# A change to a kernel

A Trainium2 kernel in raw Bass. Each change is traced through the code before it is run; then its result is given, and at the end why.

## The inputs

The reference program's inputs, by name, type and shape:

~~~text
L0_attn_x: float32 [8, 512, 128]
L0_attn_Wq: float32 [128, 128]
L0_attn_Wk: float32 [128, 128]
L0_attn_Wv: float32 [128, 128]
L0_ffn_Wqkv: float32 [6, 128, 3072]
L0_ffn_q_scale: float32 [6, 64]
L0_ffn_k_scale: float32 [6, 64]
L0_ffn_Wo: float32 [6, 1024, 128]
L0_ffn_ln_g: float32 [6, 128]
L0_ffn_ln_b: float32 [6, 128]
L0_ffn_W1: float32 [6, 128, 682]
L0_ffn_b1: float32 [6, 682]
L0_ffn_W2: float32 [6, 341, 128]
L0_ffn_b2: float32 [6, 128]
~~~

## The kernel

This version passes the check below. Parts that the changes do not touch are left out, as marked.

~~~python
from contextlib import ExitStack
import numpy as np
import concourse.bass as bass
from concourse import mybir
F32 = mybir.dt.float32
BF16 = mybir.dt.bfloat16
I32 = mybir.dt.int32
ALU = mybir.AluOpType
ACT = mybir.ActivationFunctionType
AX = mybir.AxisListType
P = 128
B, N, C = 8, 512, 128
T = N // P
EPS = 1e-5
GH, GD = 16, 8
# ... lines 16 to 23 left out
        self.sem, self.per = sem, per
    def at(self, batch, n):
        assert 1 <= n <= self.per
        return batch * self.per + self.per + n
    def before(self, batch):
        return batch * self.per + self.per
def rsqrt(eng, y, x, t, magic, steps, batch, n):
    eng.scalar_tensor_tensor(y.bitcast(I32), x.bitcast(I32), -0.5, magic, ALU.mult, ALU.add).then_inc(steps.sem, 1)
    for i in range(3):
        eng.wait_ge(steps.sem, steps.at(batch, n + 3 * i + 1))
        eng.tensor_tensor(t, y, x, ALU.mult).then_inc(steps.sem, 1)
        eng.wait_ge(steps.sem, steps.at(batch, n + 3 * i + 2))
        eng.scalar_tensor_tensor(t, t, -0.5, y, ALU.mult, ALU.mult).then_inc(steps.sem, 1)
        eng.wait_ge(steps.sem, steps.at(batch, n + 3 * i + 3))
        eng.scalar_tensor_tensor(y, t, 1.5, y, ALU.add, ALU.mult).then_inc(steps.sem, 1)
    eng.wait_ge(steps.sem, steps.at(batch, n + RSQRT_LINKS))
# ... lines 40 to 44 left out
        self.sem, self.per = sem, per
    def at(self, batch, n):
        assert 1 <= n <= self.per and batch >= 0
        return batch * self.per + n
# ... lines 49 to 51 left out
def global_attention_part(nc, x_dram, w_dram, rope_dram, ident_dram, X, sum_dram, parts_dram, maxes_dram, d):
    with ExitStack() as ctx:
        sb = lambda n, s, d=F32: ctx.enter_context(nc.sbuf_tensor(n, s, d))
        ps = lambda n, s, d=F32: ctx.enter_context(nc.psum_tensor(n, s, d))
        sem = lambda n: ctx.enter_context(nc.semaphore(n))
        tally = lambda n, per: Tally(sem("ga_" + n), per)
# ... lines 58 to 62 left out
        ident = sb("ga_ident", [P, P])
# ... lines 64 to 95 left out
        centre = sb("ga_centre", [P, P])
# ... lines 97 to 109 left out
        consts, va_set, ks_set = sem("ga_consts"), sem("ga_va_set"), sem("ga_ks_set")
# ... lines 111 to 134 left out
        where = {}
# ... lines 136 to 140 left out
        def fold_views(layer, part):
            k, f = layer % 2, s_ps[:, 0:2] if layer < EARLY else f_ps[:, where["fold", layer, part]]
# ... lines 143 to 146 left out
        def _(sp):
# ... lines 148 to 151 left out
            sp.dma_start(ident[:], ident_dram).then_inc(ident_in, 16)
            sp.dma_start(w[:], w_dram).then_inc(consts, 16)
            sp.dma_start(rope[:], rope_dram).then_inc(consts, 16)
# ... lines 155 to 157 left out
            sp.dma_start(centre[:], d["centre"]).then_inc(vec_loaded, 16)
# ... lines 159 to 171 left out
            def stack(n, i):
# ... lines 173 to 177 left out
                dst = (qs, ks)[i]
                for z in range(2):
                    for j, term in enumerate(TERMS):
                        at = 64 * z + GD * j
                        src = parts_dram[n, :, i, term[i]].rearrange("(hp z d) n -> z d hp n", z=2, d=GD)
                        sp.dma_start(dst[at:at + GD, n % 3], src[z]).then_inc(stacked[n % 3].sem, 16)
# ... lines 184 to 188 left out
            def take_maxima(n, h):
# ... lines 190 to 192 left out
                src = maxes_dram[n, h].rearrange("c (hp z t) n -> z c hp (t n)", z=2, t=T)
                for z in range(2):
                    sp.dma_start(qs[64 * z + KROWS:64 * z + AROWS, n % 3, 4 * h:4 * h + 4], src[z]).then_inc(m_rows[h].sem, 16)
# ... lines 196 to 209 left out
        def _(pe):
            pe.wait_ge(ident_in, 16)
            ring = {"used": 0, "freed": [None, None]}
            def slot(name, freed_by, value):
                k = where[name] = ring["used"] % 2
                if ring["freed"][k] is not None:
                    last, count = ring["freed"][k]
                    pe.wait_ge(last.sem, count)
                ring["freed"][k] = (freed_by, value)
                ring["used"] += 1
                return k
            def turn_tokens(b):
                pe.wait_ge(normed.sem, normed.at(b, T))
                k = slot(("x", b), x_done, x_done.at(b, 1))
                for t in range(T):
                    last = pe.transpose(f_ps[:, k, 0, t * P:(t + 1) * P], xn[:, b % 4, t], ident[:])
                last.then_inc(lt_ready.sem, 1)
            def project(n, i):
                if n is None:
                    return
                if n == 0 and i == 0:
                    pe.wait_ge(consts, 32)
# ... lines 232 to 234 left out
                if z == 0:
                    slot(("proj", n, side), prod_done, prod_done.at(n, 2 * side + 2))
                pe.matmul(f_ps[:, where["proj", n, side], z, :], w[:, i, :], X[:, n, 1:1 + N], start=True, stop=True).then_inc(proj_ready.sem, 1)
            def values(n):
                if n is None:
                    return
                if n == 0:
                    pe.wait_ge(consts, 32)
                pe.wait_ge(x_done.sem, x_done.at(n, 1))
                k = slot(("v", n), v_ready, v_ready.at(n, 1))
# ... lines 245 to 247 left out
            def first(n, i):
# ... lines 249 to 253 left out
                k = slot(("first", n, i), max_done, max_done.at(n, i + 1))
# ... lines 255 to 258 left out
            def transposed_maxima(n, h):
# ... lines 260 to 262 left out
                k = slot(("maxima", n, h), neg_done, neg_done.at(n, h + 1))
                pe.matmul(f_ps[0:MH, k, 0, 0:P], mx[:, h].rearrange("p a z t -> p (a z t)"), ident[:], start=True, stop=True).then_inc(mt_ready.sem, 1)
# ... lines 265 to 278 left out
            def meet(n, q, half):
# ... lines 280 to 291 left out
                for c in range(4):
                    last = pe.matmul(pv_ps[32 * c:32 * c + 32, lo:lo + N // 2], va[:, n % 3, kt, 4 * j + c, :], pt[:, (QUADS * n + q) % 3, c, lo:lo + N // 2],
                                     start=(kt == 0 and half == 0), stop=(kt == T - 1), skip_group_check=True)
                if half:
                    last.then_inc(pv_done.sem, 1)
            def out(n, j):
# ... lines 298 to 300 left out
                k = slot(("out", n, j), out_steps, out_steps.at(n, 2 * j + 2))
                for t in range(T):
                    last = pe.transpose(f_ps[:, k, 0, t * P:(t + 1) * P], os[:, j % 2, t * P:(t + 1) * P], ident[:])
                last.then_inc(ot_ready.sem, 1)
            def fold(n, i):
# ... lines 306 to 311 left out
                if layer >= EARLY and part < 3:
                    slot(("fold", layer, kind), late_taken, late_taken.at(layer - EARLY, kind + 1))
                elif part < 3 and i:
                    pe.wait_ge(early_taken.sem, 3 * layer + part)
                f = s_ps[:, 0:2] if layer < EARLY else f_ps[:, where["fold", layer, kind]]
# ... lines 317 to 321 left out
                elif part == 2:
# ... lines 323 to 325 left out
                    pe.matmul(f[:, 0, :], centre[:], gained[:, 0:N], start=True, stop=True)
                    pe.matmul(f[:, 1, 0:2 * P], centre[:], gained[:, N:N + 2 * P], start=True, stop=True)
                else:
                    pe.matmul(f[:, 1, 2 * P:2 * P + 2 * NC_], ident[:], pvec[:, layer, 2:2 + 2 * NC_], start=True, stop=False, skip_group_check=True)
                    for c in range(2 * NC_):
                        last = pe.matmul(f[:, 1, 2 * P + c:2 * P + c + 1], raw_1[:, k, c, :], pvec[:, layer, 1:2], start=False, stop=True, skip_group_check=True)
# ... lines 332 to 361 left out
        def _(dve):
# ... lines 363 to 369 left out
            def normalise(g):
                lo, hi = (T * x for x in GROUPS_LN[g])
                dve.wait_ge(x_in[g], 16)
                for i in range(lo, hi):
                    last = dve.bn_stats(stats[:, i, :], xt[:, i // T, i % T, :])
                last.then_inc(ln_steps.sem, 1)
                dve.wait_ge(ln_steps.sem, ln_steps.at(g, 1))
                for i in range(lo, hi):
                    last = dve.bn_aggr(mv[:, i, :], stats[:, i, :])
                last.then_inc(ln_steps.sem, 1)
                dve.wait_ge(ln_steps.sem, ln_steps.at(g, 2))
                dve.tensor_scalar(var[:, lo:hi], mv[:, lo:hi, 1], EPS, None, ALU.add).then_inc(ln_steps.sem, 1)
                dve.wait_ge(ln_steps.sem, ln_steps.at(g, 3))
                rsqrt(dve, rstd[:, lo:hi], var[:, lo:hi], tmp[:, lo:hi], magic[:].to_broadcast([P, hi - lo]), ln_steps, g, 3)
# ... lines 384 to 388 left out
            def products(n, *tiles):
                if n is None:
                    return
                for i in tiles:
                    side, z = i // 2, i % 2
                    if n == 0 and i == 0:
                        dve.wait_ge(consts, 32)
                    dve.wait_ge(proj_ready.sem, proj_ready.at(n, i + 1))
                    if n and z == 0:
                        dve.wait_ge(full_ready.sem, full_ready.at(n - 1, 6 * side + 1))
                    dve.tensor_tensor(prod[:, i, :], f_ps[:, where["proj", n, side], z, :], rope[:, z, :], ALU.mult).then_inc(prod_done.sem, 1)
            def maxima(n, *pairs):
                if n is None:
                    return
                for i in pairs:
                    k, hp, t = where["first", n, i], i // T, i % T
# ... lines 405 to 408 left out
            def negate(n, h):
                if n is None:
                    return
                k = where["maxima", n, h]
# ... lines 413 to 416 left out
            def output(n, j):
                if n is None:
                    return
                k = where["out", n, j]
# ... lines 421 to 430 left out
                dve.tensor_tensor(y[:, n % 2, :, 32 * j:32 * j + 32].rearrange("p t (c d) -> p t c d", d=GD), o[:, :, :, 0:GD],
                                  rec[:].unsqueeze(3).to_broadcast([P, T, 4, GD]), ALU.mult).then_inc(out_steps.sem, 1)
# ... lines 433 to 440 left out
            def take_late(n, i):
# ... lines 442 to 450 left out
                dst, src = fold_views(layer, part)
                dve.tensor_copy(dst, src).then_inc(late_taken.sem, 1)
# ... lines 453 to 459 left out
            def body(x_0, x_1, x_2, x_3):
                products(x_0, 0, 1); maxima(x_2, 31); maxima(x_1, 0); negate(x_2, 1); maxima(x_1, 1); products(x_0, 2, 3)
# ... lines 462 to 468 left out
        def _(act):
# ... lines 470 to 474 left out
            act.wait_ge(consts, 32)
# ... lines 476 to 478 left out
            def copy_x(b):
                act.wait_ge(lt_ready.sem, lt_ready.at(b, 1))
                act.copy(X[:, b, 1:1 + N], f_ps[:, where["x", b], 0, :]).then_inc(x_done.sem, 1)
            copy_x(0)
            def copy_values(n):
                if n is None:
                    return
                k = where["v", n]
# ... lines 487 to 501 left out
            def take_early(n, i):
# ... lines 503 to 508 left out
                dst, src = fold_views(layer, part)
                act.copy(dst, src).then_inc(early_taken.sem, 1)
# ... lines 511 to 596 left out
                cut_maxima(x_2, 1); cut_sums(x_0, 0); cut_sums(x_0, 1); cut_maxima(x_1, 0); add_tokens(x_2)
            bodies(body)
LAYERS = 6
LH, LD = 16, 64
HALF = LD // 2
INNER = LH * LD
WIN = 32
NW = N // WIN
SPAN = 2 * WIN
HID = C * 4 * 2 // 3
CHUNKS = tuple((k, min(P, HID - k)) for k in range(0, HID, P))
NC_ = len(CHUNKS)
F1 = 2 * NC_ * P + 2 * NC_
NPRE = 2 + 2 * NC_
MASKED = -1e30
TINY = 1e-24
# ... lines 613 to 619 stand in the diff
def layers_part(nc, X, d):
    with ExitStack() as ctx:
        sb = lambda n, s, dt=F32: ctx.enter_context(nc.sbuf_tensor("ly_" + n, s, dt))
        ps = lambda n, s, dt=F32: ctx.enter_context(nc.psum_tensor("ly_" + n, s, dt))
        sem = lambda n: ctx.enter_context(nc.semaphore("ly_" + n))
        tally = lambda n, per: Tally(sem(n), per)
        wqk = sb("wqk", [P, UNITS, TILES, P])
        mvo = sb("mvo", [P, LH, P])
        w1c = sb("w1c", [P, F1])
        w2 = sb("w2", [P, NC_, P])
# ... lines 630 to 640 stand in the diff
        xs = sb("xs", [P, 2, WIN + N])
        prod = sb("prod", [P, TILES, 2, N])
        sq = sb("sq", [P, TILES, N])
        nsum = sb("nsum", [P, P])
        rn = sb("rn", [P, 2, NRN])
        rnx = sb("rnx", [P, 2, T, 4, HALF])
        qr = sb("qr", [P, 2, N])
        qp = sb("qp", [P, UNITS, 2, N])
        kr = sb("kr", [P, UNITS, 2, N])
        kbd = sb("kbd", [P, 2, 2, 2, WIN + N])
        sx = sb("sx", [P, 2, T, 4, SPAN])
        smax = sb("smax", [P, 2, T, 4])
        rsum = sb("rsum", [P, 2, T, 4])
        pt = sb("pt", [P, T, LH, 2, WIN])
# ... lines 655 to 661 stand in the diff
        nq_ps = ps("nq_ps", [P, N])
        sq_sums, rt = nq_ps[:, P:P + NRN], nq_ps[:, 272:272 + NRN]
        to_ps = ps("to_ps", [P, N])
        pair_ps = ps("pair_ps", [P, 2, 2, N])
        early, consts, xs_set, kbd_set = (sem(x) for x in ("early", "consts", "xs_set", "kbd_set"))
        wqk_loaded = [tally(f"wqk_loaded_{g}", 16) for g in range(UNITS)]
        mvo_loaded = tally("mvo_loaded", 16)
        up_loaded = tally("up_loaded", 32)
        xs_ready = tally("xs_ready", 2)
        proj_ready = tally("proj_ready", 16)
        sq_done = tally("sq_done", 16)
        sq_added = tally("sq_added", 2 * UNITS)
        prod_done = tally("prod_done", 16)
        rot_done = tally("rot_done", 4 * UNITS)
        qp_loaded = tally("qp_loaded", 16 * 4 * UNITS)
        ns_ready = tally("ns_ready", UNITS)
        ns_copied = tally("ns_copied", 1)
        ss_ready = tally("ss_ready", 1)
        steps = tally("steps", STEPS)
        rnx_done = tally("rnx_done", UNITS)
        spread_ready = tally("spread_ready", UNITS)
        keys_done = tally("keys_done", UNITS)
        kbd_loaded = [tally(f"kbd_loaded_{k}", 16 * 8 * UNITS // 2) for k in range(2)]
        s_ready = tally("s_ready", UNITS)
        s_masked = tally("s_masked", UNITS)
        s_scaled = tally("s_scaled", UNITS)
        s_max = tally("s_max", UNITS)
        s_less = tally("s_less", UNITS)
        p_exp = tally("p_exp", UNITS)
        p_sum = tally("p_sum", 2 * UNITS)
        p_ready = tally("p_ready", UNITS)
        pt_done = tally("pt_done", UNITS)
        xtr_ready = tally("xtr_ready", 1)
        xt_done = tally("xt_done", 1)
        u_ready = tally("u_ready", 2 * T)
        u_copied = tally("u_copied", 2 * T)
# ... lines 698 to 706 stand in the diff
        gate_done = tally("gate_done", NC_)
        hid_done = tally("hid_done", NC_)
        ffn_ready = tally("ffn_ready", 1)
        x2_done = tally("x2_done", 1)
        sums_in = [sem(f"sums_in_{k}") for k in range(2)]
        res_ready, res_done, res_stored = sem("res_ready"), sem("res_done"), sem("res_stored")
        block = ctx.enter_context(nc.Block())
        ITEMS = LAYERS * B
        known = lambda n: n if 0 <= n < ITEMS else None
        where = {}
        LAST = ITEMS - B
        half = B // 2
        sums = lambda b: wqk[:, b].rearrange("p t c -> p (t c)") if b < half else tables[:, b - half]
        def bodies(body):
            for i in range(-1, ITEMS + 6):
                body(i, known(i + 1), *(known(i - k) for k in range(7)))
        @block.sync
        def _(sp):
            def load_wqk(layer, g):
                sp.dma_start(wqk[:, g], d["wqk"][layer][:, g]).then_inc(wqk_loaded[g].sem, 16)
            def load_mvo(layer):
                sp.dma_start(mvo[:], d["mvo"][layer]).then_inc(mvo_loaded.sem, 16)
            def load_up(layer):
                sp.dma_start(w1c[:], d["w1c"][layer]).then_inc(up_loaded.sem, 16)
                sp.dma_start(w2[:], d["w2"][layer]).then_inc(up_loaded.sem, 16)
            load_wqk(0, 0)
            sp.dma_start(tables[:], d["rot"]).then_inc(early, 16)
            sp.dma_start(few[:], d["few"]).then_inc(early, 16)
            for dst, src in ((heads, d["heads"]), (ident, d["ident"])):
# ... lines 736 to 742 stand in the diff
            sp.wait_ge(kbd_set, 1)
            def queries(n, g):
                sp.wait_ge(rot_done.sem, rot_done.at(n, 4 * g + 2))
                if n:
                    sp.wait_ge(s_ready.sem, s_ready.at(n - 1, g + 1))
                for p in range(2):
                    for half in range(2):
                        sp.dma_start(qp[64 * half:64 * half + 64, g, p], qr[64 * p:64 * p + 64, half]).then_inc(qp_loaded.sem, 16)
            def keys(n, g):
                sp.wait_ge(keys_done.sem, keys_done.at(n, g + 1))
                if UNITS * n + g >= 2:
                    sp.wait_ge(s_ready.sem, UNITS * n + g - 1)
                for p in range(2):
                    for z in range(2):
                        for half in range(2):
                            src, dst = 64 * p + 32 * z, 64 * half + 32 * z
                            sp.dma_start(kbd[dst:dst + 32, g % 2, p, z, WIN:], kr[src:src + 32, g, half]).then_inc(kbd_loaded[g % 2].sem, 16)
            def next_wqk(n, g):
                if n % B == B - 1 and n + 1 < ITEMS:
                    sp.wait_ge(proj_ready.sem, proj_ready.at(n, TILES * g + TILES))
                    load_wqk(n // B + 1, g)
            def next_mvo(n):
                if n % B == B - 1 and n + 1 < ITEMS:
                    sp.wait_ge(att_ready.sem, att_ready.at(n, 1))
                    load_mvo(n // B + 1)
            def next_up(n):
                if n % B == B - 1 and n + 1 < ITEMS:
                    sp.wait_ge(ffn_ready.sem, ffn_ready.at(n, 1))
                    load_up(n // B + 1)
            def load_sums():
                sp.wait_ge(proj_ready.sem, proj_ready.at(ITEMS - 1, 16))
                sp.dma_start(wqk[:].rearrange("p b t c -> p (b t) c"), d["sum"][0:half].rearrange("b (t p) c -> p (b t) c", p=P)).then_inc(sums_in[0], 16)
                sp.wait_ge(prod_done.sem, prod_done.at(ITEMS - 1, 16))
# ... lines 776 to 779 left out
            def body(i, x_ahead, x_0, x_1, x_2, x_3, x_4, x_5, x_6):
# ... lines 781 to 783 left out
                if x_4 is not None: next_mvo(x_4)
# ... lines 785 to 793 left out
        def _(pe):
            ring = {"used": 0, "freed": [None, None], "to": None}
            def slot(name, freed_by, value):
                k = ring["used"] % 2
                if ring["freed"][k] is not None:
                    last, count = ring["freed"][k]
                    pe.wait_ge(last.sem, count)
                ring["freed"][k] = (freed_by, value)
                ring["used"] += 1
                where[name] = k
                return k
            def take_to(freed_by, value):
                if ring["to"] is not None:
                    last, count = ring["to"]
                    pe.wait_ge(last.sem, count)
                ring["to"] = (freed_by, value)
            def project(n, *tiles):
                for j in tiles:
                    g = j // TILES
                    if j == 0:
                        pe.wait_ge(xs_ready.sem, xs_ready.at(n, 2))
                    if n % B == 0 and j % TILES == 0:
                        pe.wait_ge(wqk_loaded[g].sem, wqk_loaded[g].at(n // B, 16))
                    if 16 * n + j >= 2:
                        pe.wait_ge(prod_done.sem, 16 * n + j - 1)
                        pe.wait_ge(sq_done.sem, 16 * n + j - 1)
                    pe.matmul(pj_ps[:, j % 2, :], wqk[:, g, j % TILES, :], xs[:, n % 2, WIN:], start=True, stop=True).then_inc(proj_ready.sem, 1)
            def square_sums(n, g):
# ... lines 822 to 828 stand in the diff
                        last = pe.matmul(nq_ps[32 * t:32 * t + 32, 0:P], heads[:, g, side, :], sq[:, 2 * side, t * P:(t + 1) * P],
                                         start=(g == 0 and side == 0), stop=(g == UNITS - 1 and side == 1), skip_group_check=True)
                last.then_inc(ns_ready.sem, 1)
            def sums_by_token(n):
                pe.wait_ge(ns_copied.sem, ns_copied.at(n, 1))
# ... lines 834 to 850 stand in the diff
                k = slot(("keys", n, g), keys_done, keys_done.at(n, g + 1))
                for t in range(T):
                    last = pe.transpose(pair_ps[:, k, 0, t * P:(t + 1) * P], rnx[:, g % 2, t].rearrange("p h d -> p (h d)"), ident[:])
                last.then_inc(spread_ready.sem, 1)
            def scores(n, g):
                k = slot(("scores", n, g), s_masked, s_masked.at(n, g + 1))
                pe.wait_ge(qp_loaded.sem, qp_loaded.at(n, 16 * 4 * (g + 1)))
                pe.wait_ge(kbd_loaded[g % 2].sem, kbd_loaded[g % 2].at(n, 16 * 8 * (g // 2 + 1)))
                for t in range(T):
                    for p in range(2):
                        for c in range(4):
                            w, at = 4 * t + c, 256 * (t % 2) + 128 * p
                            last = pe.matmul(pair_ps[32 * c:32 * c + 32, k, t // 2, at:at + 128], qp[:, g, p, WIN * w:WIN * w + WIN],
                                             kbd[:, g % 2, p, :, WIN * w:WIN * w + SPAN], start=True, stop=True, skip_group_check=True)
                last.then_inc(s_ready.sem, 1)
            def token_transposes(n):
                k = slot(("xt", n), xt_done, xt_done.at(n, 1))
                for late in range(2):
                    for t in range(T):
                        at = t * P + WIN * late
                        last = pe.transpose(pair_ps[:, k, late, t * P:(t + 1) * P], xs[:, n % 2, at:at + P], ident[:])
                last.then_inc(xtr_ready.sem, 1)
            def attend(n, t):
# ... lines 874 to 876 left out
                ks = [slot(("u", n, 2 * t + j), u_copied, u_copied.at(n, 2 * t + j + 1)) for j in range(2)]
                for late in range(2):
                    for c in range(4):
                        rows = slice(32 * c, 32 * c + 32)
                        mm = pe.matmul(pair_ps[:, ks[c // 2], c % 2, :], xt[rows, late, t, :], pt[rows, t, :, late, :],
                                       start=(late == 0), stop=(late == 1), skip_group_check=True)
                        if late and c % 2:
                            mm.then_inc(u_ready.sem, 1)
            def combine(n, *hs):
                for h in hs:
                    if h == 0:
                        pe.wait_ge(u_copied.sem, u_copied.at(n, 2 * T))
                        if n % B == 0:
                            pe.wait_ge(mvo_loaded.sem, mvo_loaded.at(n // B, 16))
                        take_to(x1_done, x1_done.at(n, 1))
# ... lines 892 to 901 stand in the diff
                    if n % B == 0:
                        pe.wait_ge(up_loaded.sem, up_loaded.at(n // B, 32))
                k = slot(("up", n, c), hid_done, hid_done.at(n, c + 1))
                for side in (1, 0):
                    at = P * (NC_ * side + c)
                    pe.matmul(pair_ps[:, k, side, :], w1c[:, at:at + P], xn[:], start=True, stop=True).then_inc(h_ready.sem, 1)
            def down(n):
                for c in range(NC_):
                    pe.wait_ge(hid_done.sem, hid_done.at(n, c + 1))
                    if c == 0:
                        take_to(x2_done, x2_done.at(n, 1))
                    last = pe.matmul(to_ps[:], w2[:, c, :], hid[:, c, :], start=(c == 0), stop=(c == NC_ - 1))
                last.then_inc(ffn_ready.sem, 1)
            def turn_back(*items):
                for b in items:
                    if b == 0:
                        pe.wait_ge(prod_done.sem, prod_done.at(ITEMS - 1, 16))
                        pe.wait_ge(sq_done.sem, sq_done.at(ITEMS - 1, 16))
# ... lines 920 to 922 left out
                    for t in range(T):
                        last = pe.transpose(pj_ps[:, b % 2, t * P:(t + 1) * P], X[:, b, 1 + t * P:1 + (t + 1) * P], ident[:])
                    last.then_inc(res_ready, 1)
            def body(i, x_ahead, x_0, x_1, x_2, x_3, x_4, x_5, x_6):
                if x_1 is not None: project(x_1, 0)
                if x_4 is not None: combine(x_4, 2, 3, 4, 5)
                if x_1 is not None: project(x_1, 1)
                if x_2 is not None: spread_norms(x_2, 0); spread_norms(x_2, 1)
                if x_4 is not None: combine(x_4, 6)
                if x_1 is not None: project(x_1, 2)
                if x_4 is not None: combine(x_4, 7)
                if x_5 is not None: spread_rstd(x_5)
                if i == ITEMS + 4: turn_back(2)
                if x_4 is not None: combine(x_4, 8, 9, 10)
                if x_1 is not None: project(x_1, 3)
                if x_4 is not None: combine(x_4, 11, 12, 13, 14)
                if x_2 is not None: scores(x_2, 0)
                if x_1 is not None: square_sums(x_1, 0)
                if x_4 is not None: combine(x_4, 15)
                if x_1 is not None: project(x_1, 4)
                if x_3 is not None: attend(x_3, 0)
                if x_1 is not None: project(x_1, 5, 6)
                if x_3 is not None: attend(x_3, 1)
                if x_1 is not None: project(x_1, 7)
                if x_2 is not None: scores(x_2, 1)
                if x_5 is not None: up(x_5, 0)
                if i == ITEMS + 4: turn_back(3)
                if x_1 is not None: project(x_1, 8, 9); square_sums(x_1, 1)
                if x_3 is not None: attend(x_3, 2)
                if x_1 is not None: project(x_1, 10)
                if x_2 is not None: spread_norms(x_2, 2)
                if x_1 is not None: project(x_1, 11)
                if x_5 is not None: up(x_5, 1)
# ... lines 956 to 962 stand in the diff
                if x_5 is not None: up(x_5, 2)
                if i == ITEMS + 4: turn_back(5)
                if x_2 is not None: scores(x_2, 2); scores(x_2, 3)
                if x_1 is not None: square_sums(x_1, 3)
                if x_5 is not None: down(x_5)
# ... lines 968 to 974 stand in the diff
            turn_back(7)
        @block.vector
        def _(dve):
            dve.memset(xs[:], 0.0).then_inc(xs_set, 1)
            dve.memset(kbd[:], 0.0).then_inc(kbd_set, 1)
            dve.wait_ge(early, 32)
            def products(n, *tiles):
                for j in tiles:
                    g, k = j // TILES, j % TILES
                    dve.wait_ge(sq_done.sem, sq_done.at(n, j + 1))
                    if UNITS * n + g and k % 2 == 0:
                        dve.wait_ge(rot_done.sem, 4 * (UNITS * n + g - 1) + k + 2)
                    table = 2 * (k // 2)
                    dve.scalar_tensor_tensor(prod[:, k], pj_ps[:, j % 2, :].unsqueeze(1).to_broadcast([P, 2, N]), gains[:, n // B, k:k + 1],
                                             tables[:, table:table + 2, :], ALU.mult, ALU.mult).then_inc(prod_done.sem, 1)
            def norms(k):
                if not 0 <= k < ITEMS + LATE:
# ... lines 992 to 1005 stand in the diff
                    dve.wait_ge(h_ready.sem, h_ready.at(n - 1, 2 * NC_))
                dve.tensor_tensor(xn[:], xf[:], pair_ps[:, where["rstd", n], 0, :], ALU.mult).then_inc(xn_done.sem, 1)
            def scale_keys(n, g):
                dve.wait_ge(rot_done.sem, rot_done.at(n, 4 * g + 4))
                dve.wait_ge(spread_ready.sem, spread_ready.at(n, g + 1))
                dve.tensor_tensor(kr[:, g], kr[:, g], pair_ps[:, where["keys", n, g], 0, :].unsqueeze(1).to_broadcast([P, 2, N]),
                                  ALU.mult).then_inc(keys_done.sem, 1)
            def mask_scores(n, g):
                dve.wait_ge(s_ready.sem, s_ready.at(n, g + 1))
                if UNITS * n + g >= 2:
                    dve.wait_ge(pt_done.sem, UNITS * n + g - 1)
                dve.tensor_tensor(sx[:, g % 2], pair_ps[:, where["scores", n, g]].rearrange("p b (t h k) -> p (b t) h k", h=4, k=SPAN),
                                  mask[:].unsqueeze(2).to_broadcast([P, T, 4, SPAN]), ALU.add).then_inc(s_masked.sem, 1)
            def score_maxima(n, g):
                dve.wait_ge(s_masked.sem, s_masked.at(n, g + 1))
# ... lines 1021 to 1040 left out
            def gated(n, c):
# ... lines 1042 to 1044 left out
                dve.scalar_tensor_tensor(hid[:, c, :], pair_ps[:, where["up", n, c], 0, :], w1c[:, at:at + 1], hid[:, c, :],
# ... lines 1046 to 1054 left out
                    dve.wait_ge(sums_in[b // half], 16)
                    dve.tensor_tensor(sums(b), pj_ps[:, b % 2, :], sums(b), ALU.add).then_inc(res_done, 1)
            def body(i, x_ahead, x_0, x_1, x_2, x_3, x_4, x_5, x_6):
                if i == ITEMS + 4: add_sums(0, 1)
                if x_1 is not None: products(x_1, 3)
                if x_3 is not None: prob_blocks(x_3, 2); prob_blocks(x_3, 3)
                if x_2 is not None: mask_scores(x_2, 0); score_maxima(x_2, 0)
                if x_4 is not None: attention_sum(x_4)
                if x_1 is not None: products(x_1, 4, 5, 6, 7)
                if x_2 is not None: mask_scores(x_2, 1); score_maxima(x_2, 1)
                if x_5 is not None: gated(x_5, 0)
                if i == ITEMS + 4: add_sums(2)
                if x_2 is not None: prob_sums(x_2, 0)
                if x_1 is not None: products(x_1, 8, 9)
                if x_2 is not None: scale_keys(x_2, 2)
                if x_1 is not None: products(x_1, 10, 11)
# ... lines 1071 to 1077 stand in the diff
                if x_1 is not None: products(x_1, 14)
# ... lines 1079 to 1084 stand in the diff
                if x_2 is not None: score_maxima(x_2, 3)
                if x_1 is not None: scale_keys(x_1, 0)
                if x_0 is not None: products(x_0, 1)
                if x_2 is not None: prob_sums(x_2, 2)
                if x_4 is not None: normalise(x_4)
                if x_0 is not None: products(x_0, 2)
                if x_1 is not None: scale_keys(x_1, 1)
                if x_2 is not None: prob_sums(x_2, 3)
            bodies(body)
            add_sums(5, 6, 7)
        @block.scalar
        def _(act):
            act.wait_ge(xs_set, 1)
            def shift(dst, place):
                return (dst[0:64], X[0:64, place, 1:1 + N]), (dst[64:128], X[64:128, place, 0:N])
            def tokens(n):
# ... lines 1101 to 1105 left out
                for dst, src in shift(xs[:, n % 2, WIN:], n % B):
                    act.copy(dst, src).then_inc(xs_ready.sem, 1)
            def squares(n, *tiles):
                for j in tiles:
# ... lines 1110 to 1113 left out
                    act.activation(sq[:, k, :], pj_ps[:, j % 2, :], ACT.Square).then_inc(sq_done.sem, 1)
            def copy_sums(n):
                act.wait_ge(ns_ready.sem, ns_ready.at(n, UNITS))
                if n:
                    act.wait_ge(ss_ready.sem, ss_ready.at(n - 1, 1))
                act.copy(nsum[:], nq_ps[:, 0:P]).then_inc(ns_copied.sem, 1)
            def widen_norms(n, g):
                act.wait_ge(steps.sem, steps.at(n, STEPS))
                if UNITS * n + g >= 2:
                    act.wait_ge(spread_ready.sem, UNITS * n + g - 1)
                rk = rn[:, n % 2, 0:NSUM].rearrange("p (t r) -> p t r", t=T)[:, :, LH + 4 * g:LH + 4 * g + 4]
                act.copy(rnx[:, g % 2], rk.unsqueeze(3).to_broadcast([P, T, 4, HALF])).then_inc(rnx_done.sem, 1)
            def exponentials(n, g):
                act.wait_ge(s_scaled.sem, s_scaled.at(n, g + 1))
                act.activation(sx[:, g % 2], sx[:, g % 2], ACT.Exp).then_inc(p_exp.sem, 1)
            def copy_tokens(n):
                act.wait_ge(xtr_ready.sem, xtr_ready.at(n, 1))
                if n:
                    act.wait_ge(u_ready.sem, u_ready.at(n - 1, 2 * T))
                act.copy(xt[:].rearrange("p l t c -> p l (t c)"), pair_ps[:, where["xt", n]]).then_inc(xt_done.sem, 1)
            def take_u(n, *pairs):
                for k in pairs:
                    act.wait_ge(u_ready.sem, u_ready.at(n, k + 1))
                    if k == 0 and n:
                        act.wait_ge(att_ready.sem, att_ready.at(n - 1, 1))
                    at = 2 * (k % 2)
                    act.copy(u[:, k // 2, at:at + 2].rearrange("p c h q -> p c (h q)"), pair_ps[:, where["u", n, k]]).then_inc(u_copied.sem, 1)
            def ffn_tokens(n):
                act.wait_ge(x1_done.sem, x1_done.at(n, 1))
                if n:
# ... lines 1144 to 1154 stand in the diff
                    act.wait_ge(ffn_ready.sem, ffn_ready.at(n - 1, 1))
                at = 2 * NC_ * P + NC_ + c
                act.activation(hid[:, c, :], pair_ps[:, where["up", n, c], 1, :], ACT.Gelu, bias=w1c[:, at:at + 1]).then_inc(gate_done.sem, 1)
            def body(i, x_ahead, x_0, x_1, x_2, x_3, x_4, x_5, x_6):
                if x_2 is not None: widen_norms(x_2, 3)
                if x_3 is not None: exponentials(x_3, 3)
                if x_1 is not None: squares(x_1, 3, 4)
                if x_3 is not None: take_u(x_3, 0, 1)
                if x_1 is not None: squares(x_1, 5, 6)
                if x_3 is not None: take_u(x_3, 2)
                if x_1 is not None: squares(x_1, 7)
                if x_3 is not None: take_u(x_3, 3)
                if x_2 is not None: exponentials(x_2, 0)
                if x_5 is not None: gates(x_5, 0)
                if x_4 is not None: ffn_tokens(x_4)
                if x_1 is not None: squares(x_1, 8, 9)
                if x_3 is not None: take_u(x_3, 4, 5)
# ... lines 1172 to 1178 stand in the diff
                if x_3 is not None: take_u(x_3, 7)
                if x_1 is not None: squares(x_1, 15)
                if x_5 is not None: gates(x_5, 2)
                if x_2 is not None: exponentials(x_2, 1)
                if x_1 is not None: copy_sums(x_1)
                if x_0 is not None: tokens(x_0); squares(x_0, 0)
                if x_1 is not None: widen_norms(x_1, 0)
                if x_2 is not None: copy_tokens(x_2)
                if x_1 is not None: widen_norms(x_1, 1)
                if x_0 is not None: squares(x_0, 1)
                if x_2 is not None: exponentials(x_2, 2)
                if x_1 is not None: widen_norms(x_1, 2)
                if x_0 is not None: squares(x_0, 2)
            bodies(body)
        @block.gpsimd
        def _(pool):
            def rotate(n, g, side):
                pool.wait_ge(prod_done.sem, prod_done.at(n, TILES * g + 2 * side + 2))
                if side:
                    dst = kr[:, g]
                    if n:
                        pool.wait_ge(kbd_loaded[g % 2].sem, kbd_loaded[g % 2].at(n - 1, 16 * 8 * (g // 2 + 1)))
                else:
                    dst = qr[:]
# ... lines 1203 to 1205 left out
                pool.tensor_tensor(dst[:, 0], low[:, 0], high[:, 1], ALU.subtract).then_inc(rot_done.sem, 1)
                pool.tensor_tensor(dst[:, 1], low[:, 1], high[:, 0], ALU.add).then_inc(rot_done.sem, 1)
# ... lines 1208 to 1211 left out
            def less_max(n, g):
                pool.wait_ge(s_max.sem, s_max.at(n, g + 1))
                pool.tensor_tensor(sx[:, g % 2], sx[:, g % 2], smax[:, g % 2].unsqueeze(3).to_broadcast([P, T, 4, SPAN]),
                                   ALU.subtract).then_inc(s_less.sem, 1)
            def scale_scores(n, g):
                rq = rn[:, n % 2, 0:NSUM].rearrange("p (t r) -> p t r", t=T)[:, :, 4 * g:4 * g + 4]
                pool.wait_ge(steps.sem, steps.at(n, STEPS))
                pool.wait_ge(s_less.sem, s_less.at(n, g + 1))
                pool.tensor_tensor(sx[:, g % 2], sx[:, g % 2], rq.unsqueeze(3).to_broadcast([P, T, 4, SPAN]),
                                   ALU.mult).then_inc(s_scaled.sem, 1)
            def normal_probs(n, g):
                pool.wait_ge(p_sum.sem, p_sum.at(n, 2 * g + 2))
                pool.tensor_tensor(sx[:, g % 2], sx[:, g % 2], rsum[:, g % 2].unsqueeze(3).to_broadcast([P, T, 4, SPAN]),
                                   ALU.mult).then_inc(p_ready.sem, 1)
            def body(i, x_ahead, x_0, x_1, x_2, x_3, x_4, x_5, x_6):
# ... lines 1227 to 1244 left out
def program(nc, a):
    with nc.sbuf_tensor("x_all", [P, B, 1 + N], F32) as X:
        global_attention_part(nc, a["x"], a["ga_w"], a["ga_rope"], a["ident"], X, a["sum"], a["ga_parts"], a["ga_maxes"], a)
        layers_part(nc, X, a)
def rope_tables():
# ... lines 1250 to 1253 left out
    sign = np.where(np.arange(P) % 2 == 0, -1, 1).astype(f)
# ... lines 1255 to 1261 left out
    q_sin, q_cos, k_sin, k_cos = f(8.0) * np.sin(ang) * scale, f(8.0) * np.cos(ang) * scale, np.sin(ang) / scale, np.cos(ang) / scale
    four = [q_cos, q_sin, k_cos, k_sin]
    return np.ascontiguousarray(np.stack([np.tile(a.T, (4, 1)) for a in four], axis=1).astype(f))
def score_mask():
    q = np.arange(P) % WIN
    k = np.arange(SPAN)
    seen = (q[:, None] <= k) & (k <= q[:, None] + WIN)
    first = (np.arange(P)[:, None] >= WIN) | (k[None] >= WIN)
    m = np.zeros((P, T, SPAN), np.float32)
    m[:] = np.where(seen, 0, MASKED)[:, None]
    m[:, 0] = np.where(seen & first, 0, MASKED)
    return m
def constants():
    p = np.arange(P)
    heads = np.zeros((P, UNITS, 2, 2 * LH), np.float32)
    for g in range(UNITS):
# ... lines 1278 to 1284 stand in the diff
        "heads": heads,
        "eps": eps,
        "mask": score_mask(),
        "ga_rope": rope_tables(),
        "rot": rotation_tables(),
    }
def laid_out(i):
    a = {k: np.asarray(v) for k, v in i.items()}
    swap = np.arange(P) ^ 1
    wq, wk, wv = a["L0_attn_Wq"].T, a["L0_attn_Wk"].T, a["L0_attn_Wv"].T
    qkv = a["L0_ffn_Wqkv"].reshape(LAYERS, C, 3, LH, LD)
    qk = qkv[:, :, :2].reshape(LAYERS, C, 2, UNITS, 4, 2, HALF).transpose(0, 1, 3, 2, 5, 4, 6)
    pair = lambda m: m.reshape(LAYERS, LH // 2, P, C).transpose(0, 2, 1, 3)
    w1 = np.zeros((LAYERS, P, 2, NC_, P), np.float32)
    w2 = np.zeros((LAYERS, NC_, P, C), np.float32)
# ... lines 1300 to 1308 left out
    return {
# ... lines 1310 to 1317 left out
        "few": np.concatenate([gains.transpose(1, 0, 2).reshape(P, LAYERS * TILES), a["L0_ffn_b2"].T, np.full((P, 1), 1.0 / C, np.float32),
                               np.full((P, 1), MAGIC_BITS, np.float32)], axis=1),
    }
def kernel(**inputs):
# ... lines 1322 to 1326 left out
    arrays["mask"] = arrays["mask"].astype(ml_dtypes.bfloat16)
# ... lines 1328 to 1336 left out
~~~

## The check

Each version is built for the chip and then run in the instruction-level simulator with its race detector on. The run must end, and the outputs must be finite and agree with the reference within bounds. A version can fail by a data race, a semaphore race, a deadlock, NaN or inf, wrong values, a read of memory that it has not written, or a refusal by the build. The simulator fills memory that was never written with NaN and refuses most reads of bytes that still belong to an earlier tile.

## Change 1, to the kernel above

~~~diff
--- before.py
+++ after.py
@@ -613,7 +613,7 @@
 UNITS = 4
 TILES = 4
 NSUM = T * 2 * LH
-NRN = NSUM + T
+NRN = NSUM + 2 * T
 STEPS = 1 + RSQRT_LINKS
 LATE = 3
 NFEW = LAYERS * (TILES + 1) + 2
@@ -630,11 +630,9 @@
         few = sb("few", [P, NFEW])
         gains = few[:, 0:LAYERS * TILES].rearrange("p (l j) -> p l j", j=TILES)
         b2 = few[:, LAYERS * TILES:LAYERS * (TILES + 1)]
-        mean = few[:, NFEW - 2:NFEW - 1]
         magic = few[:, NFEW - 1:NFEW].bitcast(I32)
         tables = sb("tables", [P, 4, N])
         ident = sb("ident", [P, P])
-        centre = sb("centre", [P, P])
         heads = sb("heads", [P, UNITS, 2, 32])
         mask = sb("mask", [P, T, SPAN], BF16)
         eps = sb("eps", [P, NRN])
@@ -655,7 +653,7 @@
         xt = sb("xt", [P, 2, T, P])
         u = sb("u", [P, T, 4, LH, WIN])
         xf = sb("xf", [P, N])
-        csq = sb("csq", [P, N])
+        halves = sb("halves", [P, T, 6])
         xn = sb("xn", [P, N])
         hid = sb("hid", [P, NC_, N])
         pj_ps = ps("pj_ps", [P, 2, N])
@@ -698,9 +696,9 @@
         att_ready = tally("att_ready", 1)
         x1_done = tally("x1_done", 1)
         xf_done = tally("xf_done", 2)
-        xc_ready = tally("xc_ready", 1)
-        csq_done = tally("csq_done", 1)
-        var_ready = tally("var_ready", 1)
+        xt_turned = tally("xt_turned", 1)
+        halves_done = tally("halves_done", 1)
+        var_done = tally("var_done", 1)
         rb_ready = tally("rb_ready", 1)
         xn_done = tally("xn_done", 1)
         h_ready = tally("h_ready", 2 * NC_)
@@ -736,7 +734,7 @@
                 sp.dma_start(dst[:], src).then_inc(consts, 16)
             for g in range(1, UNITS):
                 load_wqk(0, g)
-            for dst, src in ((mask, d["mask"]), (eps, d["eps"]), (centre, d["centre"])):
+            for dst, src in ((mask, d["mask"]), (eps, d["eps"])):
                 sp.dma_start(dst[:], src).then_inc(consts, 16)
             load_mvo(0)
             load_up(0)
@@ -822,7 +820,7 @@
                 if g == 0 and n:
                     pe.wait_ge(steps.sem, steps.at(n - 1, STEPS))
                 elif g == 0:
-                    pe.wait_ge(consts, 16 * 5)
+                    pe.wait_ge(consts, 16 * 4)
                 for side in range(2):
                     pe.wait_ge(sq_added.sem, sq_added.at(n, 2 * g + side + 1))
                     for t in range(T):
@@ -834,17 +832,11 @@
                 if n:
                     pe.wait_ge(steps.sem, steps.at(n - 1, STEPS))
                 pe.transpose(sq_sums[:, 0:P], nsum[:], ident[:]).then_inc(ss_ready.sem, 1)
-            def variance(n):
-                pe.wait_ge(csq_done.sem, csq_done.at(n, 1))
-                pe.wait_ge(steps.sem, steps.at(n + LATE - 1, STEPS))
-                for t in range(T):
-                    last = pe.matmul(sq_sums[:, P + t:P + t + 1], csq[:, t * P:(t + 1) * P], mean, start=True, stop=True, skip_group_check=True)
-                last.then_inc(var_ready.sem, 1)
             def spread_rstd(n):
                 pe.wait_ge(steps.sem, steps.at(n + LATE, STEPS))
                 k = slot(("rstd", n), xn_done, xn_done.at(n, 1))
                 for t in range(T):
-                    last = pe.transpose(pair_ps[:, k, 0, t * P:(t + 1) * P], rn[:, (n + LATE) % 2, NSUM + t:NSUM + t + 1].to_broadcast([P, P]), ident[:])
+                    last = pe.transpose(pair_ps[:, k, 0, t * P:(t + 1) * P], rn[:, (n + LATE) % 2, NSUM + 2 * t + 1:NSUM + 2 * t + 2].to_broadcast([P, P]), ident[:])
                 last.then_inc(rb_ready.sem, 1)
             def spread_norms(n, g):
                 pe.wait_ge(rnx_done.sem, rnx_done.at(n, g + 1))
@@ -892,10 +884,12 @@
                     last = pe.matmul(to_ps[:], mvo[:, h, :], u[:, :, :, h, :].rearrange("p t c q -> p (t c) q"), start=(h == 0), stop=(h == LH - 1))
                     if h == LH - 1:
                         last.then_inc(att_ready.sem, 1)
-            def centred(n):
+            def turn_ffn_tokens(n):
                 pe.wait_ge(xf_done.sem, xf_done.at(n, 2))
-                k = slot(("xc", n), csq_done, csq_done.at(n, 1))
-                pe.matmul(pair_ps[:, k, 0, :], centre[:], xf[:], start=True, stop=True).then_inc(xc_ready.sem, 1)
+                k = slot(("turned", n), halves_done, halves_done.at(n, 1))
+                for t in range(T):
+                    last = pe.transpose(pair_ps[:, k, 0, t * P:(t + 1) * P], xf[:, t * P:(t + 1) * P], ident[:])
+                last.then_inc(xt_turned.sem, 1)
             def up(n, c):
                 if c == 0:
                     pe.wait_ge(xn_done.sem, xn_done.at(n, 1))
@@ -956,7 +950,7 @@
                 if i == ITEMS + 4: turn_back(4)
                 if x_2 is not None: spread_norms(x_2, 3)
                 if x_1 is not None: square_sums(x_1, 2); project(x_1, 12)
-                if x_4 is not None: centred(x_4)
+                if x_4 is not None: turn_ffn_tokens(x_4)
                 if x_1 is not None: project(x_1, 13)
                 if x_3 is not None: attend(x_3, 3)
                 if x_1 is not None: project(x_1, 14, 15)
@@ -968,7 +962,6 @@
                 if i == ITEMS + 4: turn_back(6)
                 if x_2 is not None: token_transposes(x_2)
                 if x_1 is not None: sums_by_token(x_1)
-                if x_4 is not None: variance(x_4)
                 if x_3 is not None: combine(x_3, 0, 1)
                 if i == ITEMS + 3: turn_back(0, 1)
             bodies(body)
@@ -992,14 +985,30 @@
                     return
                 lo, hi = (0 if k < ITEMS else NSUM), (NRN if k >= LATE else NSUM)
                 if k == 0:
-                    dve.wait_ge(consts, 16 * 5)
+                    dve.wait_ge(consts, 16 * 4)
                 if k < ITEMS:
                     dve.wait_ge(ss_ready.sem, ss_ready.at(k, 1))
                 if k >= LATE:
-                    dve.wait_ge(var_ready.sem, var_ready.at(k - LATE, 1))
+                    dve.wait_ge(var_done.sem, var_done.at(k - LATE, 1))
                 dve.scalar_tensor_tensor(sq_sums[:, lo:hi], sq_sums[:, lo:hi], TINY, eps[:, lo:hi], ALU.max, ALU.add).then_inc(steps.sem, 1)
                 dve.wait_ge(steps.sem, steps.at(k, 1))
                 rsqrt(dve, rn[:, k % 2, lo:hi], sq_sums[:, lo:hi], rt[:, lo:hi], magic.to_broadcast([P, hi - lo]), steps, k, 1)
+            def token_halves(n):
+                dve.wait_ge(xt_turned.sem, xt_turned.at(n, 1))
+                if n:
+                    dve.wait_ge(var_done.sem, var_done.at(n - 1, 1))
+                k = where["turned", n]
+                for t in range(T):
+                    last = dve.bn_stats(halves[:, t, :], pair_ps[:, k, 0, t * P:(t + 1) * P])
+                last.then_inc(halves_done.sem, 1)
+            def variances(n):
+                dve.wait_ge(halves_done.sem, halves_done.at(n, 1))
+                dve.wait_ge(steps.sem, steps.at(n + LATE - 1, STEPS))
+                if n + LATE < ITEMS:
+                    dve.wait_ge(ss_ready.sem, ss_ready.at(n + LATE, 1))
+                for t in range(T):
+                    last = dve.bn_aggr(sq_sums[:, NSUM + 2 * t:NSUM + 2 * t + 2], halves[:, t, :])
+                last.then_inc(var_done.sem, 1)
             def normalise(n):
                 dve.wait_ge(rb_ready.sem, rb_ready.at(n, 1))
                 if n:
@@ -1071,7 +1080,9 @@
                 if x_5 is not None: gated(x_5, 1)
                 if i == ITEMS + 4: add_sums(3)
                 if x_2 is not None: scale_keys(x_2, 3)
-                if x_1 is not None: products(x_1, 12, 13)
+                if x_1 is not None: products(x_1, 12)
+                if x_4 is not None: token_halves(x_4)
+                if x_1 is not None: products(x_1, 13)
                 if x_2 is not None: prob_blocks(x_2, 0)
                 if x_5 is not None: gated(x_5, 2)
                 if i == ITEMS + 4: add_sums(4)
@@ -1079,6 +1090,7 @@
                 if x_2 is not None: mask_scores(x_2, 2); score_maxima(x_2, 2); prob_sums(x_2, 1)
                 if x_5 is not None: ffn_sum(x_5)
                 if x_1 is not None: products(x_1, 15)
+                if x_4 is not None: variances(x_4)
                 norms(i - 1)
                 if x_2 is not None: prob_blocks(x_2, 1); mask_scores(x_2, 3)
                 if x_0 is not None: products(x_0, 0)
@@ -1144,11 +1156,6 @@
                     act.wait_ge(xn_done.sem, xn_done.at(n - 1, 1))
                 for dst, src in shift(xf[:], n % B):
                     act.copy(dst, src).then_inc(xf_done.sem, 1)
-            def centred_squares(n):
-                act.wait_ge(xc_ready.sem, xc_ready.at(n, 1))
-                if n:
-                    act.wait_ge(var_ready.sem, var_ready.at(n - 1, 1))
-                act.activation(csq[:], pair_ps[:, where["xc", n], 0, :], ACT.Square).then_inc(csq_done.sem, 1)
             def gates(n, c):
                 act.wait_ge(h_ready.sem, h_ready.at(n, 2 * c + 1))
                 if c == 0 and n:
@@ -1172,7 +1179,6 @@
                 if x_1 is not None: squares(x_1, 10, 11)
                 if x_5 is not None: gates(x_5, 1)
                 if x_1 is not None: squares(x_1, 12)
-                if x_4 is not None: centred_squares(x_4)
                 if x_1 is not None: squares(x_1, 13)
                 if x_3 is not None: take_u(x_3, 6)
                 if x_1 is not None: squares(x_1, 14)
@@ -1278,7 +1284,7 @@
         for side in range(2):
             heads[p, g, side, LH * side + 4 * g + p // HALF] = 1
     eps = np.zeros((P, NRN), np.float32)
-    eps[:, NSUM:] = EPS
+    eps[:, NSUM + 1::2] = EPS
     return {
         "ident": np.eye(P, dtype=np.float32),
         "centre": (np.eye(P) - 1.0 / C).astype(np.float32),
~~~

### Trace

1. The diff, in order.
- NRN becomes NSUM + 2*T. It widens `eps`, `rn`, `sq_sums` and `rt`.
- `mean`, `centre` and `csq` go; `halves` [P, 4, 6] comes.
- Tallies `xc_ready`, `csq_done` and `var_ready` become `xt_turned`, `halves_done` and `var_done`.
- The `consts` loads lose `centre`, and two waits change from 16*5 to 16*4.
- PE `variance` goes; `spread_rstd` reads column NSUM+2t+1.
- `centred` becomes `turn_ffn_tokens`: four transposes into a `pair_ps` slot.
- DVE gains `token_halves` and `variances`; `norms` waits on `var_done`.
- The DVE body gets two calls, ACT loses `centred_squares`, and `eps` is filled at odd late columns.

2. Sizes. NSUM = 4*2*16 = 128, so NRN = 136. `sq_sums` is `nq_ps[:, 128:264]` and `rt` is `nq_ps[:, 272:408]`. These do not overlap, and both lie in one 512-column bank. SBUF loses 512 + 2048 bytes and gains 96 + 32 + 16 bytes per partition, so space shrinks.

3. Constants. The first load loop carries heads and ident, the second mask and eps: 4 loads, 64 counts. Both printed waits ask for `16 * 4`. Waiting for the total leaves no partial-count ambiguity. `ident` for the new transposes is covered because PE passed that wait in `square_sums(0, 0)`, long before `turn_ffn_tokens(0)`. Unprinted lines could hold another use of a removed name; nothing printed does.

4. Columns. `bn_aggr` writes `sq_sums[:, NSUM + 2 * t:NSUM + 2 * t + 2]`: mean at 128, 130, 132, 134 and variance at 129, 131, 133, 135. `eps[:, NSUM + 1::2] = EPS` fills 129, 131, 133, 135. `spread_rstd` takes NSUM+2t+1, the same four.
Could the mean columns produce NaN? A negative or zero mean passes through `TINY, ... ALU.max`, giving at least 1e-24, plus eps 0. Its root is about 1e12; in the iteration y*x is about 1e-12 and t*-0.5*y about -0.5, so all is finite. Nobody reads those roots.

5. Meaning. `pe.transpose(..., xf[:, t*P:(t+1)*P], ident[:])` puts tokens on partitions and the 128 channels on the free axis. `bn_stats` over the channels and then `bn_aggr` give one variance per token, as global `normalise` does when it uses `mv[:, lo:hi, 1]`. The old path averaged squares of centred values with weight 1/C, the same population variance. `normalise` still multiplies uncentred `xf` by the spread root, so that part is unaltered.

6. Operand rules. `bn_stats` reads one fp32 PSUM tensor; `bn_aggr` reads SBUF `halves` and writes fp32 to PSUM. The Trainium skill's PSUM page lets VectorE read PSUM and write it with 4-byte dtypes, with at most one PSUM tensor input. The four transposes fill 512 fp32 columns, one bank.

7. Who else touches the `nq_ps` bank while `variances` writes it? In body i, n = i-4 and n+LATE = i-1 = x_1.
- Take n = 0, i = 4. The waits are `steps.at(2, STEPS)` and `ss_ready.at(3, 1)`. The latter follows PE's transpose, which follows `ns_copied.at(3, 1)`, the end of ACT's `copy_sums(3)` read, which followed all of `square_sums(3, *)`.
- The next PE write is `square_sums(4, 0)`, waiting `steps.at(3, STEPS)`, produced by `norms(3)` after `var_done`. ACT reads again only after that.
- Tail, n = ITEMS-1 = 47: n+LATE = 50 is past ITEMS, so only `steps.at(49, STEPS)` is awaited. The last PE write, `sums_by_token(47)`, preceded `norms(47)`.
- n = 45: k = 48, the wait is `steps.at(47, STEPS)`, and `norms(47)` itself waited `ss_ready.at(47, 1)`. The bank is exclusive throughout.

8. Does a stale `first_mm` matter? The removed matmuls carried start=True in this bank; their loss clears fewer bits. The `square_sums` groups still start afresh after `steps`, and no other PE write falls inside a group.

9. Same-engine hazards on DVE. The skill's VectorE page says the drain does not make a read-after-write safe.
- `bn_aggr` waits `halves_done.at(n, 1)`, raised by the fourth `bn_stats`; the queue is FIFO.
- `norms` waits `var_done.at(k - LATE, 1)`.
- Rewriting `halves` waits `var_done.at(n - 1, 1)`.
- Rewriting the late columns waits `steps.at(n + LATE - 1, STEPS)`, after the last rsqrt reader.

10. Is `xf` overwritten early now that its reader changed? `ffn_tokens(n)` waits `xn_done.at(n - 1, 1)`. That follows `rb_ready`, then `steps.at(n-1+LATE, STEPS)`, then `var_done`, `halves_done` and `xt_turned`: the transposes have finished.

11. Slots, a possible deadlock. On PE, order is up(x_5, 1), keys 3, turned, then u6 and u7. Turned reuses the slot of up 1, freed by `gated(x_5, 1)`. u6 reuses keys 3, freed by `scale_keys(x_2, 3)`. u7 reuses turned, freed by `halves_done`.
DVE order is gated 1, scale_keys 3, products 12, `token_halves`. Products 12 needs projection 12 and ACT square 12; PE issues projection 12 before turned. So DVE reaches `token_halves` without PE's attend 3.
PE's turned needs `xf_done`, from ACT `ffn_tokens(x_4)`, which precedes squares 8; that needs `attention_sum(x_4)`, earlier on DVE. The chain is acyclic.

12. Does moving products 13 behind `token_halves` close a loop through the pool? PE issues projection 13 only after turned, so products 13 could never have preceded `square_sums(x_1, 2)` or turned. Project 15 needs 16n+14 products, that is through tile 13, which DVE reaches after `token_halves`. The loop stays open. The pool's body is left out, but nothing it awaits has moved behind a new dependency on it.

13. `variances(x_4)` sits after products 15 and before `norms(i - 1)`, which already waits the same `ss_ready`. PE's `sums_by_token(x_1)` needs `ns_copied`, from ACT after square 15, all ahead of it. The tail at i = 51 has x_4 = 47 and `norms(50)`, the last valid k, so counts match.

14. Weighing. No fault found. The riskiest new access is DVE's `bn_aggr` into the shared `nq_ps` bank, closed by `dve.wait_ge(ss_ready.sem, ss_ready.at(n + LATE, 1))` together with PE's wait on `steps` before the next square sums. What remains is a hidden use of a removed name or count. The forecast is that the version passes.

Verdict before the run: it passes the check (chance of passing: 90 in 100).

### Result

The version passed the check. It also gave the right result on a Trainium2 chip.

## Why change 1 passed

A near version failed with a data race:

~~~text
PsumBankConflict: PSUM bank conflict (core 0): DVE WRITE(ly_nq_ps) and the earlier PE WRITE(ly_nq_ps) both use PSUM bank 2, partitions 0-31, and nothing orders them: the earlier instruction is PE instruction #3174 and engine DVE is only synchronized with PE instructions through #3125.
Prior Instruction I-10723 :  PE Matmult wait:S[ly_steps]>=33 out=[dt.float32@ly_nq_ps_set+128:[[512, 128], [1, 128]]] in=[dt.float32@ly_ident_set:[[128, 128], [1, 128]], dt.float32@ly_nsum_set:[[128, 128], [1, 128]]] start_tensor_calc=True stop_tensor_calc=True is_transpose=True tile_size=(128, 128) tile_position=(0, 0)  update:S[ly_ss_ready]++1
[cut]
~~~

From that version to this one:

~~~diff
--- before.py
+++ after.py
@@ -1005,4 +1005,6 @@
                 dve.wait_ge(halves_done.sem, halves_done.at(n, 1))
                 dve.wait_ge(steps.sem, steps.at(n + LATE - 1, STEPS))
+                if n + LATE < ITEMS:
+                    dve.wait_ge(ss_ready.sem, ss_ready.at(n + LATE, 1))
                 for t in range(T):
                     last = dve.bn_aggr(sq_sums[:, NSUM + 2 * t:NSUM + 2 * t + 2], halves[:, t, :])
~~~

The delicate place is `variances`. The per-token variance used to be written into `sq_sums` by PE matmuls, in `variance(x_4)` issued right after `sums_by_token(x_1)`. Both of these writes to that PSUM bank were then on one queue. Now DVE's `bn_aggr` writes columns 256 to 263 of `nq_ps`, while PE's transpose of `nsum` writes columns 128 to 255 of the same bank. The columns are disjoint, but the message and the Trainium skill's PSUM page agree that a conflict goes by bank and quadrant, not by address.

The near version lacked only the wait on `ss_ready`. Its message names the pair: a DVE write to `ly_nq_ps` and the PE transpose of `ly_nsum` that waits for `ly_steps` >= 33. With STEPS = 11, 33 is `steps.at(2, STEPS)`, so the transpose is `sums_by_token(3)`, in the body that also runs `variances(0)`. Both wait for `norms(2)`, and their other waits, `ns_copied` for the transpose and `halves_done` for `variances`, do not order one against the other.

`dve.wait_ge(ss_ready.sem, ss_ready.at(n + LATE, 1))` closes this, because that transpose increments `ss_ready`. It also covers `square_sums(3, ...)` and ACT's `copy_sums(3)`, which precede the transpose. Afterwards PE's `square_sums` waits for `steps`, which `norms` finishes only after `var_done`. From n = 45 on, `norms(47)` has already waited for the last transpose.

The trace in hindsight. The forecast was right. Step 7 decided it: it ran `variances(0)` against `sums_by_token(3)`, the next square sums and the tail, and closed each by a printed wait. The near version's failure confirms that this wait was needed. Step 12 rested partly on the left-out Pool body, and steps 3 and 14 left open a removed name or another count in unprinted lines; the result settles both, since the version built and ran to the end. It also settles the slot ordering of step 11 as free of deadlock in that run.

To carry over. When a write into a shared PSUM bank moves from PE to another engine, the PE queue order that protected it is gone. Look for explicit waits that cover every PE write and every other engine's access of that bank and quadrant, directly or through an earlier wait, even where the columns differ.
